# A change to a kernel

A Trainium2 kernel in raw Bass. Each change is traced through the code before it is run; then its result is given, and at the end why.

## The inputs

From the reference program:

~~~python
kernel_name = 'mk_xattn_ffn_d2_seqx_r4_fa2ed1'
~~~

The reference program's inputs, by name, type and shape:

~~~text
x: float32 [4, 1024, 256]
ctx_768: float32 [4, 77, 192]
mask_BxS2_bk0: bool [4, 77]
mask_BxS2_bf1: bool [4, 77]
L0_xattn_ln_x_g: float32 [192]
L0_xattn_ln_x_b: float32 [192]
L0_xattn_ln_l_g: float32 [256]
L0_xattn_ln_l_b: float32 [256]
L0_xattn_qn_g: float32 [64]
L0_xattn_kn_g: float32 [64]
L0_xattn_Wq: float32 [256, 256]
L0_xattn_Wkv: float32 [512, 192]
L0_xattn_Wlkv: float32 [512, 256]
L0_xattn_Wo: float32 [256, 256]
L0_xattn_bo: float32 [256]
L0_ffn_router_w: float32 [8, 256]
L0_ffn_w1: float32 [8, 1024, 256]
L0_ffn_b1: float32 [8, 1024]
L0_ffn_w2: float32 [8, 256, 1024]
L0_ffn_b2: float32 [8, 256]
L1_xattn_Wq: float32 [256, 256]
L1_xattn_Wk: float32 [192, 256]
L1_xattn_Wv: float32 [192, 256]
L1_xattn_Wo: float32 [256, 256]
L1_ffn_gate_w: float32 [256, 8]
L1_ffn_w1: float32 [8, 256, 512]
L1_ffn_w2: float32 [8, 256, 512]
L1_ffn_w3: float32 [8, 512, 256]
~~~

## The kernel

This version passes the check below. Parts that the changes do not touch are left out, as marked.

~~~python
from contextlib import ExitStack
import concourse.bass as bass
from concourse import mybir
F32 = mybir.dt.float32
F16 = mybir.dt.float16
I32 = mybir.dt.int32
U32 = mybir.dt.uint32
U8 = mybir.dt.uint8
ALU = mybir.AluOpType
ACT = mybir.ActivationFunctionType
AX = mybir.AxisListType
P = 128
B = 4
S = 1024
T = B * S // P
TB = S // P
D = 256
DC = 192
M = 77
# ... lines 20 to 27 left out
E = 8
F0, F1 = 1024, 512
WS = 64.0
# ... lines 31 to 35 left out
    def sb(self, name, shape, dt=F32):
        return self.stack.enter_context(self.nc.sbuf_tensor(name, shape, dt))
    def ps(self, name, shape, dt=F32):
        return self.stack.enter_context(self.nc.psum_tensor(name, shape, dt))
    def sem(self, name):
        handle = self.nc.alloc_semaphore(name=name)
        self.own.append(handle)
        return handle
# ... lines 44 to 49 left out
def setup(nc, mem, g):
    g.x = mem.sb("x_sb", [P, T, D])
    g.ident = mem.sb("ident", [P, P])
    g.ident16 = mem.sb("ident16", [P, P], F16)
    g.ones = mem.sb("ones", [P, P])
    g.neghalf = mem.sb("neghalf", [P, 64])
    g.ctxT = mem.sb("ctxT", [P, 2, B, MP])
    g.stats = mem.sb("stats", [P, T, 6])
    g.mean = mem.sb("mean", [P, T])
# ... lines 59 to 76 stand in the diff
        m = Mem(nc, st)
        ctx = m.sb("ctx", [M, B, DC])
# ... lines 79 to 84 left out
        rstd = m.sb("rstd_c", [M, B])
# ... lines 86 to 101 left out
        v_step, p_step = m.sem("c_v_step"), m.sem("c_p_step")
        t_done, ev, kv_done, sq_done = m.sem("c_t_done"), m.sem("c_ev"), m.sem("c_kv"), m.sem("c_sq")
        x_step, ld_next = m.sem("c_x"), m.sem("ld_next")
        hi_done, kt_done, kt_ev = m.sem("c_hi"), m.sem("c_ktd"), m.sem("c_ktev")
# ... lines 106 to 122 left out
        def _(act):
# ... lines 124 to 138 left out
            act.activation(lnT[:, 0], tr[:, 2, 0:B * M].rearrange("p (b m) -> p b m", b=B), ACT.Identity,
                           bias=bx[:, 0:1], scale=gx[:, 0:1]).then_inc(ev, 1)
            act.activation(lnT[0:DC - P, 1], tr[0:DC - P, 3, 0:B * M].rearrange("p (b m) -> p b m", b=B),
                           ACT.Identity, bias=bx[0:DC - P, 1:2], scale=gx[0:DC - P, 1:2]).then_inc(ev, 1)
            act.wait_ge(kv_done, 1)
            act.activation(sq[:], kv[:, :, 0:D], ACT.Square).then_inc(sq_done, 1)
            act.copy(g.vctx[:], kv[:, :, D:2 * D]).then_inc(sq_done, 1)
            act.wait_ge(v_step, 16)
            act.copy(khl[:, :, 0:3:2, :], kn[:].rearrange("p (h o) d -> p h o d", o=1).to_broadcast([M, B * H0, 2, HD0])
                     ).then_inc(hi_done, 1)
            act.wait_ge(kt_done, 1)
            t16 = tr[:].bitcast(F16)
            for n in range(4):
                act.copy(g.kctx[:, n // 2, (n % 2) * 8:(n % 2) * 8 + 8, 0:M],
                         t16[:, n, 0:8 * MP].rearrange("p (h m) -> p h m", h=8)[:, :, 0:M]).then_inc(kt_ev, 1)
# ... lines 154 to 169 stand in the diff
            pool.wait_ge(g.consts, 4)
            pool.wait_ge(v_step, 9)
            pool.tensor_tensor(rstd[:], ve[:], g.neghalf[0:M, 0:B], ALU.pow).then_inc(p_step, 1)
            pool.wait_ge(v_step, 15)
            pool.tensor_tensor(rn[:], ss[:], g.neghalf[0:M, 0:B * H0], ALU.pow).then_inc(p_step, 1)
# ... lines 175 to 181 stand in the diff
                if t0 == 0:
# ... lines 183 to 189 left out
            for b in range(B):
# ... lines 191 to 197 stand in the diff
            token_rows(0, T // 2)
            dve.wait_ge(sq_done, 1)
            dve.tensor_reduce(ss[:], sq[:].rearrange("p b (h d) -> p (b h) d", d=HD0), AX.X,
                              ALU.add).then_inc(v_step, 1)
            dve.wait_ge(v_step, 14)
            dve.tensor_scalar(ss[:], ss[:], 1.0 / HD0, RMS_EPS ** 2, ALU.mult, ALU.max).then_inc(v_step, 1)
# ... lines 204 to 210 stand in the diff
                              rn[:].rearrange("p (b h o) -> p b h o", b=B, o=1).to_broadcast([M, B, H0, HD0]),
                              ALU.mult).then_inc(v_step, 1)
            dve.wait_ge(ld_g, 16 * 7)
            dve.scalar_tensor_tensor(g.gain[:], gq[:], SCALE0, gk[:], ALU.mult, ALU.mult).then_inc(v_step, 1)
            dve.wait_ge(v_step, 17)
            dve.tensor_reduce(gabs[:], g.gain[:], AX.X, ALU.max, apply_absolute_value=True).then_inc(v_step, 1)
            dve.wait_ge(v_step, 18)
            dve.tensor_scalar(g.shift[:, B:B + 1], gabs[:], -float(HD0), None, ALU.mult).then_inc(v_step, 1)
            dve.tensor_scalar(g.shift[0:M, 0:B], mask[:], 1.0, -MASKED, ALU.subtract, ALU.mult).then_inc(v_step, 1)
            dve.wait_ge(v_step, 20)
            dve.tensor_scalar(g.shift[0:M, 0:B], g.shift[0:M, 0:B], g.shift[0:M, B:B + 1], None,
                              ALU.add).then_inc(v_step, 1)
            dve.wait_ge(hi_done, 1)
# ... lines 224 to 229 left out
            def turn(src, k0):
                for b in range(B):
                    pe.transpose(tr[:, k0, b * M:(b + 1) * M], src[:, b, 0:P], g.ident[0:M, 0:M])
                    last = pe.transpose(tr[0:DC - P, k0 + 1, b * M:(b + 1) * M], src[:, b, P:DC],
                                        g.ident[0:M, 0:M])
                last.then_inc(t_done, 1)
# ... lines 236 to 267 left out
def attention0(nc, g):
# ... lines 269 to 272 left out
    with ExitStack() as st:
# ... lines 274 to 297 left out
        sc = lo[:].rearrange("p (s j) q -> p s j q", s=2)
        po = [mid[:, i, :] for i in range(2)]
        pden = hi[:, 0, :]
        py = hi[:, 1, :].rearrange("p (c d) -> p c d", c=2)
        def y_bank(i):
            return py if i < 3 else pden.rearrange("p (c d) -> p c d", c=2)
        z_done, t1_done, e1_done, mm_done = m.sem("l_z"), m.sem("l_t1"), m.sem("l_e1"), m.sem("l_mm")
        sq_done, v_ev, ss_done, rn_done, qk_done = m.sem("l_sq"), m.sem("l_v"), m.sem("l_ss"), m.sem("l_rn"), m.sem("l_qk")
        hi_done, lo_done, t3_done, e3_act, e3_dve = m.sem("l_hi"), m.sem("l_lo"), m.sem("l_t3"), m.sem("l_e3a"), m.sem("l_e3v")
# ... lines 307 to 310 left out
        recycle(nc, g, m)
# ... lines 312 to 325 stand in the diff
        def pipeline(stages):
            for s in range(-1, TB + LAG):
                for stage, lag, start in stages:
# ... lines 329 to 335 left out
        def _(pe):
# ... lines 337 to 470 left out
            def high(first, l):
                t, i = first + l, l % 2
                act.wait_ge(n_done, t + 1)
                if l >= 2:
                    act.wait_ge(t3_done, t - 1)
                act.copy(hl[:, i, :, 0:3:2, :],
                         qk[:, i].rearrange("p (h o) d -> p h o d", o=1).to_broadcast([P, 2 * H0, 2, HD0])).then_inc(hi_done, 1)
# ... lines 478 to 536 left out
            def center(first, l):
                t, i = first + l, l % 2
                if l >= 2:
                    dve.wait_ge(t1_done, t - 1)
                dve.tensor_scalar(z[:, i:i + 1, :], g.x[:, bass.ds(t, 1), :], g.mean[:, bass.ds(t, 1)],
                                  g.rstd[:, bass.ds(t, 1)], ALU.subtract, ALU.mult).then_inc(z_done, 1)
# ... lines 543 to 561 left out
            def low(first, l):
                t, i = first + l, l % 2
                dve.wait_ge(hi_done, t + 1)
                dve.tensor_tensor(hl[:, i, :, 1, :], qk[:, i], hl[:, i, :, 0, :], ALU.subtract).then_inc(lo_done, 1)
# ... lines 566 to 607 left out
def hold(eng, g, sem, value):
    eng.wait_ge(sem, value)
    eng.wait_ge(g.consts, 4)
C = 2
# ... lines 612 to 682 stand in the diff
            pool.wait_ge(g.stat_steps, summed)
            for t0, t1 in ((0, 4), (4, T)):
                pool.tensor_tensor(g.rstd[:, t0:t1], stat_ve[:, t0:t1], g.neghalf[:, t0:t1], ALU.pow
# ... lines 686 to 856 stand in the diff
                last.then_inc(v_step, 1)
            dve.wait_ge(v_step, n[0])
            step(dve.tensor_scalar(cnti[:], l2[:, T - 1, :], float(C * P - 1), None, ALU.add))
            step(dve.tensor_scalar(cntj[:], cnti[:], (C * P).bit_length() - 1, None, ALU.logical_shift_right))
            step(dve.tensor_copy(cnt[:], cntj[:]))
# ... lines 862 to 894 stand in the diff
    NU = 8
    Q = 4
    HQ = NF // 2
    TAIL = 2 * ((NT - 2) // 2)
# ... lines 899 to 909 stand in the diff
        hh = m.sb(nm("hh"), [P, 2, NF, C * P], F16)
        hl = m.sb(nm("hl"), [P, 2, NF, C * P], F16)
        ysb = m.sb(nm("ysb"), [P, 2, C, D])
# ... lines 913 to 915 left out
        pz = [m.ps(nm(f"pzt{i}"), [P, 4, C * P], F16) for i in range(2)]
        ph = m.ps(nm("ph"), [P, Q, 2, C * P])
        py = [m.ps(nm(f"pyt{i}"), [P, 2, D]) for i in range(C)]
        ld = [m.sem(nm(f"zld{i}")) for i in range(2)]
        sto = [m.sem(nm(f"yst{i}")) for i in range(2)]
        t_done, zev = m.sem(nm("tt")), m.sem(nm("zev"))
        b1_ld, b2_ld, ybias = (m.sem_if(layer == 0, nm(n)) for n in ("b1_ld", "b2_ld", "yb"))
# ... lines 923 to 929 stand in the diff
        def expert_of(eng, i):
# ... lines 931 to 971 stand in the diff
                    for k in range(4):
                        last = pe.transpose(pz[s][:, k, c * P:(c + 1) * P], zt[:, s, c, k * P:(k + 1) * P], g.ident16[:])
                last.then_inc(t_done, 1)
# ... lines 975 to 1057 left out
                def high(q):
                    if layer == 0:
                        act.wait_ge(act_done, HQ * i + q + 1)
                    else:
                        act.wait_ge(g_done, HQ * i + q + 1)
                    if not early and q == 0:
                        act.wait_ge(dn_done, C * i - C)
                    src = gt if layer else h32
                    act.copy(hh[:, s, 2 * q:2 * q + 2, :], src[:, q % 2]).then_inc(hi_done, 1)
# ... lines 1067 to 1073 left out
        def _(dve):
# ... lines 1075 to 1079 left out
            def hidden(i, s, early):
                if layer:
                    for q in range(HQ):
                        if not (early and s == 0):
                            dve.wait_ge(lo_done, HQ * i + q - 1)
# ... lines 1085 to 1092 left out
                src = gt if layer else h32
                for q in range(HQ):
# ... lines 1095 to 1156 stand in the diff
    with ExitStack() as st:
        m = Mem(nc, st)
        wk = m.sb("wk1", [P, 2, D])
# ... lines 1160 to 1168 left out
        ld, pool_done, mm_done, v_step, v_ev = m.sem("k_ld"), m.sem("k_pool"), m.sem("k_mm"), m.sem("k_v"), m.sem("k_vev")
# ... lines 1170 to 1230 left out
def attention1(nc, g, at):
    R = 4
    LAG = 4
    SLOT = 4
    C = 4
# ... lines 1236 to 1242 left out
        sm = m.sb("sm1", [P, SLOT, H1])
# ... lines 1244 to 1251 left out
        rstd = m.sb("rstd1", [P, R])
# ... lines 1253 to 1256 left out
        z_done, t_done, zT_ev, q_done, q_ev = (m.sem("b_" + n) for n in ("z", "t", "zTev", "q", "qev"))
# ... lines 1258 to 1263 left out
        ld = [m.sem(f"b_ld{i}") for i in range(2)]
# ... lines 1265 to 1403 left out
            def center(base, c):
                t = base + c
                if c > 1:
                    dve.wait_ge(t_done, t - 1)
                i = c % R
                dve.wait_ge(root_done, t + 1)
                dve.tensor_scalar(z[:, c % 2:c % 2 + 1, :], g.x[:, bass.ds(t, 1), :], mv[:, i, 0:1],
                                  rstd[:, i:i + 1], ALU.subtract, ALU.mult).then_inc(z_done, 1)
# ... lines 1412 to 1487 left out
def program(nc, a, out):
    g = Names()
# ... lines 1490 to 1496 stand in the diff
        mem = Mem(nc, whole)
        setup(nc, mem, g)
        with ExitStack() as st:
# ... lines 1500 to 1506 stand in the diff
            g.bl = m.sb("bl", [P, 2])
# ... lines 1508 to 1511 left out
        wA = mem.sb("weights_a", [P, 2, E, 2 * F0], F16)
        def blocks(w, offset):
            return lambda part, e: w[:, part, bass.ds(e, 1), offset:offset + PIECE]
        def block_of(w, part, e, offset, n):
            return w[:, part, bass.ds(e, 1), offset:offset + n].rearrange("p o n -> p (o n)")
        def rows_of(w, k0, k):
            return lambda e: w[bass.ds(e, 1), k0 * P:(k0 + k) * P, :].rearrange("o (k p) f -> p (o k) f", p=P)
# ... lines 1519 to 1526 stand in the diff
        with ExitStack() as st:
            m = Mem(nc, st)
            at = Names()
# ... lines 1530 to 1535 left out
            attention1(nc, g, at)
        g.phase = "e1_"
# ... lines 1538 to 1545 stand in the diff
def kernel(**inputs):
# ... lines 1547 to 1555 left out
~~~

## The check

Each version is built for the chip and then run in the instruction-level simulator with its race detector on. The run must end, and the outputs must be finite and agree with the reference within bounds. A version can fail by a data race, a semaphore race, a deadlock, NaN or inf, wrong values, a read of memory that it has not written, or a refusal by the build. The simulator fills memory that was never written with NaN and refuses most reads of bytes that still belong to an earlier tile.

## Change 1, to the kernel above

~~~diff
--- before.py
+++ after.py
@@ -59,18 +59,15 @@
     g.rstd = mem.sb("rstd", [P, T])
     g.gain = mem.sb("gain", [P, HD0])
     g.shift = mem.sb("shift", [P, B + 1])
-    g.pos = mem.sb("pos", [P, T, 2], U32)
     g.expert = mem.sb("expert", [1, NT], I32)
-    g.ecol = mem.sb("ecol", [P, NT])
-    g.meta = mem.sb("meta", [P, T, 4])
+    g.slot_token = mem.sb("slot_token", [P, NT * C], U32)
+    g.slot_weight = mem.sb("slot_weight", [P, NT * C])
     g.cleared = mem.sem("cleared")
     g.marked = mem.sem("marked")
     g.x_in = mem.sem("x_in")
     g.consts = mem.sem("consts")
     g.stat_steps, g.stat_roots = mem.sem("stat_steps"), mem.sem("stat_roots")
     g.stat_seen, g.stat_runs = 0, 1
-    g.moved = [mem.sem(f"moved{i}") for i in range(4)]
-    g.moved_before = 0
     g.x_home = mem.sem("x_home")
 def attention0_inputs(nc, g, a):
     with ExitStack() as st:
@@ -154,16 +151,12 @@
             act.wait_ge(kt_ev, 4)
         @block.gpsimd
         def _(pool):
-            pool.memset(g.zeros[:], 0.0).then_inc(p_step, 1)
             pool.memset(g.blank[:], 0.0).then_inc(g.marked, 1)
             pool.memset(g.ident[:], 0.0).then_inc(p_step, 1)
             pool.memset(g.ident16[:], 0.0).then_inc(p_step, 1)
             pool.memset(g.ones[:], 1.0).then_inc(g.consts, 1)
             pool.memset(g.neghalf[:], -0.5).then_inc(g.consts, 1)
-            pool.wait_ge(p_step, 3)
-            marks = g.zeros[:, :, D:D + 1]
-            pool.iota(marks, pattern=[[P, C], [0, 1]], base=B * S, channel_multiplier=1,
-                      allow_small_or_imprecise_dtypes=True).then_inc(g.marked, 1)
+            pool.wait_ge(p_step, 2)
             for t in (g.ident, g.ident16):
                 pool.affine_select(out=t[:], in_=t[:], compare_op=ALU.not_equal, fill=1.0, base=0,
                                    pattern=[[-1, P]], channel_multiplier=1).then_inc(g.consts, 1)
@@ -175,7 +168,7 @@
             pool.wait_ge(g.stat_steps, 7)
             pool.tensor_tensor(g.rstd[:], tok_ve[:], g.neghalf[:, 0:T], ALU.pow).then_inc(g.stat_roots, 1)
             pool.wait_ge(g.stat_roots, 1)
-            pool.wait_ge(p_step, 5)
+            pool.wait_ge(p_step, 4)
         @block.vector
         def _(dve):
             def token_rows(t0, t1):
@@ -191,7 +184,7 @@
                 dve.bn_aggr(mv[:, b, :], stats[:, b, :]).then_inc(v_step, 1)
             dve.wait_ge(v_step, 8)
             dve.tensor_scalar(ve[:], mv[:, :, 1], LN_EPS, None, ALU.add).then_inc(v_step, 1)
-            dve.wait_ge(p_step, 4)
+            dve.wait_ge(p_step, 3)
             for b in range(B):
                 dve.tensor_scalar(zc[:, b, :], ctx[:, b, :], mv[:, b, 0:1], rstd[:, b:b + 1],
                                   ALU.subtract, ALU.mult).then_inc(v_step, 1)
@@ -204,7 +197,7 @@
             token_rows(T // 2, T)
             dve.wait_ge(x_step, T)
             summarise(dve, g, tmp, tok_ve, True)
-            dve.wait_ge(p_step, 5)
+            dve.wait_ge(p_step, 4)
             dve.wait_ge(sq_done, 2)
             dve.tensor_tensor(kn[:].rearrange("p (b h) d -> p b h d", b=B),
                               kv[:, :, 0:D].rearrange("p b (h d) -> p b h d", d=HD0),
@@ -312,14 +305,12 @@
         block = st.enter_context(nc.Block())
         @block.sync
         def _(sp):
-            sp.wait_ge(g.marked, 2)
-            for zs in g.zs:
-                for c in range(C):
-                    sp.dma_start(zs.rearrange("(n c p) d -> p n c d", p=P, c=C)[:, :, c, :],
-                                 g.zeros[:, c:c + 1, :].to_broadcast([P, NT, ROW // 2])).then_inc(g.cleared, 16)
+            sp.wait_ge(g.marked, 1)
             for spare in g.spare:
                 sp.dma_start(spare.rearrange("(c p) d -> p c d", p=P), g.blank[:]).then_inc(g.cleared, 16)
-            sp.wait_ge(g.cleared, 96)
+            sp.dma_start(g.zrows[B * S:B * S + SPARE, :].rearrange("(c p) d -> p c d", p=P), g.blank[:].bitcast(F16)
+                         ).then_inc(g.cleared, 16)
+            sp.wait_ge(g.cleared, 48)
         def rows(k):
             return P if k < TB else M
         LAG = 4
@@ -612,71 +603,96 @@
 NT = (2 * B * S + E * (C * P - 1)) // (C * P)
 SLOTS = NT * C * P
 PIECE = 1024
-ROW = 2 * D + 8
 SPARE = C * P
-def route(nc, g, layer, gate, first_pieces, last_pieces):
+def route(nc, g, layer, gate, weights):
     R = 4
-    GROUP = T // (E // 2)
-    assert len(first_pieces) == 2
-    late = [(src, dst, e) for src, dst in last_pieces for e in range(E)]
-    EACH = T // len(late)
-    NP = 2 * E
+    RINGS = (3, 2)
+    HELD = sum(RINGS)
+    COLS = 2 * T
+    WAYS = 8
+    pieces = [(src, dst, e) for src, dst in weights for e in range(E)]
+    at_tile = [t for t in range(T) if len(pieces) == T or t % 4 < 3]
+    assert len(at_tile) == len(pieces)
     with ExitStack() as st:
         m = Mem(nc, st)
         nm = g.name
         stat_tmp = m.sb(nm("stat_tmp"), [P, 4, T])
         stat_ve = m.sb(nm("stat_ve"), [P, T])
-        z = m.sb(nm("z"), [P, 4, D])
-        zr = m.sb(nm("zr"), [P, R, D])
-        zrow = m.sb(nm("zrow"), [P, R, ROW // 2])
-        zhl = zrow[:].bitcast(F16)
-        stage = m.sb(nm("stage"), [P, 4, PIECE])
+        z = m.sb(nm("z"), [P, R, D])
+        zhl = m.sb(nm("zhl"), [P, R, 2 * D], F16)
+        stage = m.sb(nm("stage"), [P, HELD, PIECE])
         zTs = m.sb(nm("zTs"), [P, 2, 2, P])
         gw = m.sb(nm("gw"), [P, 2, E])
         upper = m.sb(nm("upper"), [P, P])
         rev = m.sb(nm("rev"), [P, E])
         tiles = m.sb(nm("tiles"), [P, NT, E])
-        lg, l2, oh0, oh1, wk, wk2, ex = (m.sb(nm(f"r{i}"), [P, T, E]) for i in range(7))
-        m0, m1, r0, e1, sm, den, pf = (m.sb(nm(f"c{i}"), [P, T]) for i in range(7))
+        ecol = m.sb(nm("ecol"), [P, NT])
+        lanes = m.sb(nm("lanes"), [P, P])
+        blocks = m.sb(nm("blocks"), [P, NT * C])
+        spare = m.sb(nm("spare"), [P, NT * C])
+        ids = m.sb(nm("ids"), [P, 2, T])
+        lg, l2, oh0 = (m.sb(nm(f"r{i}"), [P, T, E]) for i in range(3))
+        oh1, wk, wk2, ex = (z[:, i, :].rearrange("p (t e) -> p t e", e=E) for i in range(4))
+        m0, m1, r0, e1, sm, den = (m.sb(nm(f"c{i}"), [P, T]) for i in range(6))
+        slot, lane, block_of, low8, token, share = (m.sb(nm(f"s{i}"), [P, 2, T]) for i in range(6))
+        sloti, lanei, low8i = (m.sb(nm(f"si{i}"), [P, 2, T], I32) for i in range(3))
         cnt, cumt, base = (m.sb(nm(f"e{i}"), [P, E]) for i in range(3))
         cnti, cntj = (m.sb(nm(f"ei{i}"), [P, E], I32) for i in range(2))
         pz = [m.ps(nm(f"pz{i}"), [P, 4, P]) for i in range(2)]
         plg = m.ps(nm("plg"), [P, 512])
         prk = m.ps(nm("prk"), [P, 512])
         ptot = m.ps(nm("ptot"), [P, 512])
+        pinv = m.ps(nm("pinv"), [P, 512])
+        lane_hot = [stage[:, i, :].rearrange("p (w l) -> p w l", w=WAYS) for i in range(2)]
+        apart = [stage[:, 2 + i, :].rearrange("p (w l) -> p w l", w=WAYS) for i in range(2)]
+        FIT = PIECE // (2 * NT * C)
+        def block_hot(c, n=2, half=0):
+            first = (2 * (c % FIT) + half) * NT * C
+            return stage[:, 4, first:first + n * NT * C]
         ld, z_done, hi_done, lo_done = m.sem(nm("ld")), m.sem(nm("z_")), m.sem(nm("hi")), m.sem(nm("lo"))
         t_done, ev, lg_done, p_step = m.sem(nm("t")), m.sem(nm("ev")), m.sem(nm("lg")), m.sem(nm("p"))
         v_step, ex_done, rk_done = m.sem(nm("v")), m.sem(nm("ex")), m.sem(nm("rk"))
-        meta_done = m.sem(nm("meta"))
-        w_ld = [m.sem(nm(f"w_ld{i}")) for i in range(4)]
-        w_hi, w_lo, zr_done = m.sem(nm("w_hi")), m.sem(nm("w_lo")), m.sem(nm("zr_"))
+        stored = [m.sem(nm(f"stored{i}")) for i in range(R)]
+        w_ld = [m.sem(nm(f"w_ld{i}")) for i in range(HELD)]
+        w_hi, w_lo_dve, w_lo_pool = m.sem(nm("w_hi")), m.sem(nm("w_lov")), m.sem(nm("w_lop"))
+        apart_done, lane_done, block_done, inv_done = (m.sem(nm(n)) for n in ("apart", "lane", "blk", "inv"))
         summed, roots = g.stat_seen + 7, g.stat_runs
         g.stat_runs += 2
-        sc, before = g.moved, g.moved_before
-        g.moved_before += 32 * (T // R)
         recycle(nc, g, m)
         block = st.enter_context(nc.Block())
+        def ring(j):
+            return RINGS[0] * (j % 2) + j // 2 % RINGS[j % 2]
+        def low_sem(j):
+            return w_lo_pool if j % 2 else w_lo_dve
+        NP = len(pieces)
         @block.sync
         def _(sp):
+            def fetch(j):
+                src, _, e = pieces[j]
+                r = ring(j)
+                if j // 2 >= RINGS[j % 2]:
+                    sp.wait_ge(low_sem(j), j // 2 - RINGS[j % 2] + 1)
+                sp.dma_start(stage[:, r:r + 1, :].rearrange("p o (k n) -> p (o k) n", k=src(0).shape[1]), src(e)
+                             ).then_inc(w_ld[r], 16)
+            def store(t):
+                sp.wait_ge(lo_done, t + 1)
+                sp.dma_start(g.zrows[t * P:(t + 1) * P, :], zhl[:, t % R, :]).then_inc(stored[t % R], 16)
             sp.dma_start(gw[:], gate.rearrange("(k p) e -> p k e", p=P)).then_inc(ld, 16)
+            for j in range(HELD):
+                fetch(j)
             for b in range(B):
                 sp.dma_start(g.rows[layer][b * S:(b + 1) * S, :].rearrange("(t p) d -> p t d", p=P),
                              g.x[:, b * TB:(b + 1) * TB, :]).then_inc(g.x_home, 16)
-            def fetch(n, early):
-                for r in range(4):
-                    src = first_pieces[r % 2][0]
-                    if not early:
-                        sp.wait_ge(w_lo, 4 * n - 4 + r + 1)
-                    sp.dma_start(stage[:, r:r + 1, :].rearrange("p o (k n) -> p (o k) n", k=src(0).shape[1]),
-                                 src(2 * n + r // 2)).then_inc(w_ld[r], 16)
-            fetch(0, True)
-            with sp.Fori(1, E // 2) as n:
-                fetch(n, False)
-            for j, (src, _, e) in enumerate(late):
-                r = j % 4
-                sp.wait_ge(w_lo, NP + j - 3)
-                sp.dma_start(stage[:, r:r + 1, :].rearrange("p o (k n) -> p (o k) n", k=src(0).shape[1]), src(e)
-                             ).then_inc(w_ld[r], 16)
+            n = HELD
+            for t in range(T):
+                store(t)
+                if n < NP and at_tile[n - HELD] < t:
+                    fetch(n)
+                    n += 1
+            for j in range(n, NP):
+                fetch(j)
+            for i in range(R):
+                sp.wait_ge(stored[i], 16 * (T // R))
             sp.wait_ge(g.x_home, 16 * B * (layer + 1))
         @block.gpsimd
         def _(pool):
@@ -686,171 +702,157 @@
                                    ).then_inc(g.stat_roots, 1)
             pool.affine_select(out=upper[:], in_=g.ones[:], compare_op=ALU.is_gt, fill=0.0, base=0,
                                pattern=[[1, P]], channel_multiplier=-1).then_inc(p_step, 1)
-            pool.iota(rev[:], pattern=[[-1, E]], base=E, channel_multiplier=0,
-                      allow_small_or_imprecise_dtypes=True).then_inc(p_step, 1)
-            pool.iota(tiles[:], pattern=[[1, NT], [0, E]], base=0, channel_multiplier=0,
-                      allow_small_or_imprecise_dtypes=True).then_inc(p_step, 1)
-            pool.iota(g.meta[:, :, 0:1], pattern=[[P, T], [0, 1]], base=0, channel_multiplier=1,
-                      allow_small_or_imprecise_dtypes=True).then_inc(p_step, 1)
-            pool.wait_ge(v_step, PLACED)
-            for t in range(T):
-                pool.wait_ge(lo_done, t + 1)
-                pool.wait_ge(meta_done, t + 1)
-                for k in range(2):
-                    pool.indirect_dma_start(g.zs[layer], bass.IndirectOffsetOnAxis(ap=g.pos[:, t, k:k + 1], axis=0),
-                                            zrow[:, t % R, :], None).then_inc(sc[t % R], 16)
-            for i in range(R):
-                pool.wait_ge(sc[i], before + 32 * (T // R))
+            for out, pattern, start, by_row in (
+                    (rev[:], [[-1, E]], E, 0), (tiles[:], [[1, NT], [0, E]], 0, 0), (lanes[:], [[1, P]], 0, 0),
+                    (blocks[:], [[P, NT * C]], 0, 0), (spare[:], [[0, NT], [P, C]], B * S, 1),
+                    (ids[:], [[0, 2], [P, T]], -B * S, 1)):
+                pool.iota(out, pattern=pattern, base=start, channel_multiplier=by_row,
+                          allow_small_or_imprecise_dtypes=True).then_inc(p_step, 1)
+            for j in range(1, NP, 2):
+                _, dst, e = pieces[j]
+                pool.wait_ge(w_hi, j + 1)
+                pool.scalar_tensor_tensor(dst(1, e), stage[:, ring(j):ring(j) + 1, :], WS, dst(0, e),
+                                          ALU.mult, ALU.subtract).then_inc(w_lo_pool, 1)
+            pool.wait_ge(w_lo_pool, NP // 2)
         @block.tensor
         def _(pe):
             pe.wait_ge(ld, 16)
-            def turn(t, i, early):
+            def turn(t):
                 pe.wait_ge(z_done, t + 1)
-                if not early:
+                if t >= 2:
                     pe.wait_ge(ev, t - 1)
                 for k in range(2):
-                    last = pe.transpose(pz[i % 2][:, k, :], z[:, i, k * P:(k + 1) * P], g.ident[:])
+                    last = pe.transpose(pz[t % 2][:, k, :], z[:, t % R, k * P:(k + 1) * P], g.ident[:])
                 last.then_inc(t_done, 1)
-            def logits(t, i):
+            def logits(t):
                 pe.wait_ge(ev, t + 1)
                 for k in range(2):
-                    last = pe.matmul(plg[:, bass.ds(t * E, E)], zTs[:, i, k, :], gw[:, k, :],
+                    last = pe.matmul(plg[:, t * E:(t + 1) * E], zTs[:, t % 2, k, :], gw[:, k, :],
                                      start=(k == 0), stop=(k == 1))
                 last.then_inc(lg_done, 1)
-            turn(0, 0, True)
-            for i in range(1, 4):
-                turn(i, i, i == 1)
-                logits(i - 1, (i - 1) % 2)
-            with pe.Fori(1, T // 4) as n:
-                for i in range(4):
-                    turn(4 * n + i, i, False)
-                    logits(4 * n + i - 1, (i - 1) % 2)
-            logits(T - 1, 1)
-            pe.wait_ge(p_step, 3)
+            turn(0)
+            for t in range(1, T):
+                turn(t)
+                logits(t - 1)
+            logits(T - 1)
+            pe.wait_ge(p_step, 7)
             pe.wait_ge(v_step, CHOSEN)
-            sel = wk[:].rearrange("p t e -> p (t e)")
+            sel = z[:, 1, :]
             pe.matmul(prk[:, 0:T * E], upper[:], sel, start=True, stop=True)
             pe.matmul(ptot[:, 0:T * E], g.ones[:], sel, start=True, stop=True).then_inc(rk_done, 1)
+            for c in range(COLS):
+                if c % WAYS == 0:
+                    pe.wait_ge(lane_done, c // WAYS + 1)
+                pe.wait_ge(block_done, 2 * c + 2)
+                pe.matmul(pinv[:, 0:2 * NT * C], lane_hot[c // WAYS % 2][:, c % WAYS, :], block_hot(c),
+                          start=(c == 0), stop=(c == COLS - 1)).then_inc(inv_done, 1)
         @block.scalar
         def _(act):
-            def copy_out(t, i, early):
+            def copy_out(t):
                 act.wait_ge(t_done, t + 1)
-                if not early:
+                if t >= 2:
                     act.wait_ge(lg_done, t - 1)
-                act.copy(zTs[:, i], pz[i][:, 0:2, :]).then_inc(ev, 1)
-            def high(r, loads, dst, e):
-                hold(act, g, w_ld[r], 16 * loads)
-                act.mul(dst(0, e), stage[:, r:r + 1, :], WS).then_inc(w_hi, 1)
-            def group(n, early):
-                for r in range(GROUP):
-                    copy_out(GROUP * n + r, r % 2, early and r < 2)
-                    if r % 2 == 0:
-                        high(r // 2, n + 1, first_pieces[r // 2 % 2][1], 2 * n + r // 4)
-            group(0, True)
-            with act.Fori(1, E // 2) as n:
-                group(n, False)
-            def scatter_high(t):
-                act.wait_ge(zr_done, t + 1)
+                act.copy(zTs[:, t % 2], pz[t % 2][:, 0:2, :]).then_inc(ev, 1)
+            def token_high(t):
                 if t >= R:
-                    act.wait_ge(sc[t % R], before + 32 * (t // R))
-                act.copy(zhl[:, t % R, 0:D], zr[:, t % R, :]).then_inc(hi_done, 1)
-            for t in range(R):
-                scatter_high(t)
+                    act.wait_ge(stored[t % R], 16 * (t // R))
+                act.copy(zhl[:, t % R, 0:D], z[:, t % R, :]).then_inc(hi_done, 1)
+            def weight_high(j):
+                _, dst, e = pieces[j]
+                act.wait_ge(w_ld[ring(j)], 16 * (j // 2 // RINGS[j % 2]) + 16)
+                act.mul(dst(0, e), stage[:, ring(j):ring(j) + 1, :], WS).then_inc(w_hi, 1)
+            n = 0
+            for t in range(T):
+                copy_out(t)
+                token_high(t)
+                if n < NP and at_tile[n] == t:
+                    weight_high(n)
+                    n += 1
             act.wait_ge(v_step, SHIFTED)
-            act.activation(ex[:], l2[:], ACT.Exp).then_inc(ex_done, 1)
+            act.activation(ex, l2[:], ACT.Exp).then_inc(ex_done, 1)
             act.activation(e1[:], sm[:], ACT.Exp).then_inc(ex_done, 1)
-            for t in range(T):
-                if t >= R:
-                    scatter_high(t)
-                if t % EACH == 0:
-                    j = t // EACH
-                    high(j % 4, E // 2 + j // 4 + 1, late[j][1], late[j][2])
+            act.wait_ge(p_step, 7)
+            act.wait_ge(w_lo_dve, (NP + 1) // 2)
+            act.wait_ge(v_step, LANES)
+            for s in range(COLS // WAYS):
+                if s >= 2:
+                    act.wait_ge(lane_done, s - 1)
+                for w in range(WAYS):
+                    c = s * WAYS + w
+                    last = act.activation(apart[s % 2][:, w, :], lanes[:], ACT.Abs,
+                                          bias=lane[:].rearrange("p k t -> p (k t)")[:, c:c + 1])
+                last.then_inc(apart_done, 1)
+                act.wait_ge(apart_done, s + 1)
+                if s >= 2:
+                    act.wait_ge(inv_done, WAYS * (s - 1))
+                act.activation(lane_hot[s % 2], apart[s % 2], ACT.Relu, bias=g.ones[:, 0:1], scale=-1.0
+                               ).then_inc(lane_done, 1)
         def over_e(x):
             return x.rearrange("p (t o) -> p t o", o=1).to_broadcast([P, T, E])
         def over_t(x, n=T, p=P):
             return x.rearrange("p (o e) -> p o e", o=1).to_broadcast([p, n, E])
         @block.vector
         def _(dve):
-            def center(t, i, early):
-                if not early:
-                    dve.wait_ge(t_done, t - 3)
-                dve.tensor_scalar(z[:, i:i + 1, :], g.x[:, bass.ds(t, 1), :], g.mean[:, bass.ds(t, 1)],
-                                  g.rstd[:, bass.ds(t, 1)], ALU.subtract, ALU.mult).then_inc(z_done, 1)
-            def weight_low(r, before, dst, e):
-                hold(dve, g, w_hi, before + 1)
-                dve.scalar_tensor_tensor(dst(1, e), stage[:, r:r + 1, :], WS, dst(0, e), ALU.mult, ALU.subtract
-                                         ).then_inc(w_lo, 1)
-            def group(n, final):
-                for r in range(0, GROUP, 2):
-                    weight_low(r // 2, 4 * n + r // 2, first_pieces[r // 2 % 2][1], 2 * n + r // 4)
-                    for i in range(4, 6):
-                        if not (final and r + i >= GROUP):
-                            center(GROUP * n + r + i, (r + i) % 4, False)
+            def center(t):
+                if t >= R:
+                    dve.wait_ge(t_done, t - R + 1)
+                dve.tensor_scalar(z[:, t % R, :], g.x[:, t, :], g.mean[:, t:t + 1], g.rstd[:, t:t + 1],
+                                  ALU.subtract, ALU.mult).then_inc(z_done, 1)
+            def token_low(t):
+                dve.wait_ge(hi_done, t + 1)
+                dve.tensor_tensor(zhl[:, t % R, D:2 * D], z[:, t % R, :], zhl[:, t % R, 0:D], ALU.subtract
+                                  ).then_inc(lo_done, 1)
+            def weight_low(j):
+                _, dst, e = pieces[j]
+                dve.wait_ge(w_hi, j + 1)
+                dve.scalar_tensor_tensor(dst(1, e), stage[:, ring(j):ring(j) + 1, :], WS, dst(0, e),
+                                         ALU.mult, ALU.subtract).then_inc(w_lo_dve, 1)
             summarise(dve, g, stat_tmp, stat_ve, False)
             dve.wait_ge(g.stat_roots, roots + 1)
-            for t in range(4):
-                center(t, t, True)
-            dve.wait_ge(g.stat_roots, roots + 2)
-            with dve.Fori(0, E // 2 - 1) as n:
-                group(n, False)
-            group(E // 2 - 1, True)
-            def low(t):
-                dve.wait_ge(hi_done, t + 1)
-                dve.tensor_tensor(zhl[:, t % R, D:2 * D], zr[:, t % R, :], zhl[:, t % R, 0:D], ALU.subtract
-                                  ).then_inc(lo_done, 1)
-            def scatter_rows(t):
-                if t >= R:
-                    dve.wait_ge(lo_done, t - R + 1)
-                dve.tensor_scalar(zr[:, t % R, :], g.x[:, t, :], g.mean[:, t:t + 1], g.rstd[:, t:t + 1],
-                                  ALU.subtract, ALU.mult).then_inc(zr_done, 1)
-                if t >= 1:
-                    low(t - 1)
-            def label(t):
-                if t >= R:
-                    dve.wait_ge(sc[t % R], before + 32 * (t // R))
-                dve.tensor_copy(zrow[:, t % R, D:D + 4], g.meta[:, t, :]).then_inc(meta_done, 1)
-            def late_piece(t):
-                if t % EACH == EACH - 1:
-                    j = t // EACH
-                    weight_low(j % 4, NP + j, late[j][1], late[j][2])
             for t in range(R):
-                scatter_rows(t)
+                if t == 1:
+                    dve.wait_ge(g.stat_roots, roots + 2)
+                center(t)
+            j = 0
+            for t in range(T):
+                token_low(t)
+                if t + R < T:
+                    dve.wait_ge(lo_done, t + 1)
+                    center(t + R)
+                if j < NP and at_tile[j] < t:
+                    weight_low(j)
+                    j += 2
+            for j in range(j, NP, 2):
+                weight_low(j)
             n = [0]
             def step(ins):
                 n[0] += 1
                 ins.then_inc(v_step, 1)
                 dve.wait_ge(v_step, n[0])
             dve.wait_ge(lg_done, T)
-            dve.wait_ge(p_step, 4)
+            dve.wait_ge(lo_done, T)
+            dve.wait_ge(p_step, 7)
             step(dve.tensor_copy(lg[:].rearrange("p t e -> p (t e)"), plg[:, 0:T * E]))
             for src, top, oh in ((lg, m0, oh0), (l2, m1, oh1)):
                 step(dve.tensor_reduce(top[:], src[:], AX.X, ALU.max))
-                step(dve.tensor_tensor(wk[:], src[:], over_e(top[:]), ALU.is_equal))
-                step(dve.tensor_tensor(wk2[:], wk[:], over_t(rev[:]), ALU.mult))
-                step(dve.tensor_reduce(r0[:], wk2[:], AX.X, ALU.max))
+                step(dve.tensor_tensor(wk, src[:], over_e(top[:]), ALU.is_equal))
+                step(dve.tensor_tensor(wk2, wk, over_t(rev[:]), ALU.mult))
+                step(dve.tensor_reduce(r0[:], wk2, AX.X, ALU.max))
                 step(dve.tensor_tensor(oh[:], over_t(rev[:]), over_e(r0[:]), ALU.is_equal))
                 if src is lg:
                     step(dve.scalar_tensor_tensor(l2[:].rearrange("p t e -> p (t e)"), oh0[:].rearrange("p t e -> p (t e)"),
                                                   MASKED, lg[:].rearrange("p t e -> p (t e)"), ALU.mult, ALU.add))
-            step(dve.tensor_tensor(wk[:], oh0[:], oh1[:], ALU.add))
+            step(dve.tensor_tensor(wk, oh0[:], oh1, ALU.add))
             assert n[0] == CHOSEN
             step(dve.tensor_tensor(l2[:], lg[:], over_e(m0[:]), ALU.subtract))
             step(dve.tensor_tensor(sm[:], m1[:], m0[:], ALU.subtract))
             assert n[0] == SHIFTED, n[0]
-            step(dve.tensor_tensor(wk2[:], oh0[:], over_t(rev[:]), ALU.mult))
-            step(dve.tensor_reduce(r0[:], wk2[:], AX.X, ALU.add))
-            step(dve.tensor_scalar(g.meta[:, :, 3], r0[:], -1.0, float(E), ALU.mult, ALU.add))
-            dve.wait_ge(ex_done, 2)
-            step(dve.tensor_reduce(den[:], ex[:], AX.X, ALU.add))
-            step(dve.tensor_scalar(den[:], den[:], 1e-9, 1.0, ALU.mult, ALU.add))
-            step(dve.tensor_tensor(den[:], den[:], e1[:], ALU.add))
-            step(dve.reciprocal(r0[:], den[:]))
-            step(dve.tensor_tensor(g.meta[:, :, 2], r0[:], e1[:], ALU.mult))
-            step(dve.tensor_tensor(g.meta[:, :, 1], r0[:], g.meta[:, :, 2], ALU.subtract))
             dve.wait_ge(rk_done, 1)
+            dve.wait_ge(ex_done, 1)
+            step(dve.tensor_reduce(den[:], ex, AX.X, ALU.add))
             tot = ptot[:, 0:T * E].rearrange("p (t e) -> p t e", e=E)
-            step(dve.tensor_copy(ex[:], tot))
-            step(dve.tensor_scalar(wk2[:], ex[:], 0.0, 1.0, ALU.mult, ALU.add))
+            step(dve.tensor_copy(ex, tot))
+            step(dve.tensor_scalar(wk2, ex, 0.0, 1.0, ALU.mult, ALU.add))
             for e in range(E):
                 last = dve.tensor_tensor_scan(l2[:, :, e], wk2[:, :, e], ex[:, :, e], 0.0, ALU.mult, ALU.add)
                 n[0] += 1
@@ -862,33 +864,44 @@
             step(dve.tensor_tensor_scan(cumt[:], wk2[:, 0, :], cnt[:], 0.0, ALU.mult, ALU.add))
             step(dve.tensor_tensor(base[:], cumt[:], cnt[:], ALU.subtract))
             step(dve.tensor_scalar(base[:], base[:], float(C * P), None, ALU.mult))
-            step(dve.tensor_tensor(l2[:], l2[:], ex[:], ALU.subtract))
+            step(dve.tensor_tensor(l2[:], l2[:], ex, ALU.subtract))
             step(dve.tensor_tensor(l2[:], l2[:], prk[:, 0:T * E].rearrange("p (t e) -> p t e", e=E), ALU.add))
             step(dve.tensor_tensor(l2[:], l2[:], over_t(base[:]), ALU.add))
             for k, oh in enumerate((oh0, oh1)):
-                step(dve.tensor_tensor(wk2[:], oh[:], l2[:], ALU.mult))
-                step(dve.tensor_reduce(pf[:], wk2[:], AX.X, ALU.add))
-                step(dve.tensor_copy(g.pos[:, :, k], pf[:]))
-            assert n[0] == PLACED, n[0]
+                step(dve.tensor_tensor(wk2, oh[:], l2[:], ALU.mult))
+                step(dve.tensor_reduce(slot[:, k, :], wk2, AX.X, ALU.add))
+            step(dve.tensor_copy(sloti[:], slot[:]))
+            step(dve.tensor_scalar(lanei[:], sloti[:], P - 1, None, ALU.bitwise_and))
+            step(dve.tensor_scalar(lane[:], lanei[:], -1.0, None, ALU.mult))
+            assert n[0] == LANES, n[0]
+            step(dve.tensor_tensor(block_of[:], slot[:], lane[:], ALU.add))
+            step(dve.tensor_scalar(low8i[:], sloti[:], C * P - 1, None, ALU.bitwise_and))
+            step(dve.tensor_scalar(low8[:], low8i[:], -1.0, None, ALU.mult))
+            step(dve.tensor_tensor(token[:], ids[:], low8[:], ALU.add))
+            dve.wait_ge(ex_done, 2)
+            step(dve.tensor_scalar(den[:], den[:], 1e-9, 1.0, ALU.mult, ALU.add))
+            step(dve.tensor_tensor(den[:], den[:], e1[:], ALU.add))
+            step(dve.reciprocal(share[:, 0, :], den[:]))
+            step(dve.tensor_tensor(share[:, 1, :], share[:, 0, :], e1[:], ALU.mult))
+            dve.wait_ge(w_lo_dve, (NP + 1) // 2)
+            dve.wait_ge(w_lo_pool, NP // 2)
+            flat = [x[:].rearrange("p k t -> p (k t)") for x in (block_of, token, share)]
+            for c in range(COLS):
+                if c >= FIT:
+                    dve.wait_ge(inv_done, c - FIT + 1)
+                for half in range(2):
+                    dve.tensor_scalar(block_hot(c, 1, half), blocks[:], flat[0][:, c:c + 1], flat[1 + half][:, c:c + 1],
+                                      ALU.is_equal, ALU.mult).then_inc(block_done, 1)
             step(dve.tensor_tensor(tiles[:], tiles[:], over_t(cumt[:], NT), ALU.is_ge))
-            step(dve.tensor_reduce(g.ecol[:], tiles[:], AX.X, ALU.add))
-            step(dve.tensor_scalar(g.ecol[:], g.ecol[:], float(E - 1), None, ALU.min))
-            step(dve.tensor_copy(g.expert[:], g.ecol[0:1, :]))
-            for t in range(T):
-                if t >= R:
-                    scatter_rows(t)
-                late_piece(t)
-                if t < R:
-                    label(t)
-                elif t > R:
-                    label(t - 1)
-            label(T - 1)
-            low(T - 1)
-            dve.wait_ge(lo_done, T)
-            dve.wait_ge(meta_done, T)
+            step(dve.tensor_reduce(ecol[:], tiles[:], AX.X, ALU.add))
+            step(dve.tensor_scalar(ecol[:], ecol[:], float(E - 1), None, ALU.min))
+            step(dve.tensor_copy(g.expert[:], ecol[0:1, :]))
+            dve.wait_ge(inv_done, COLS)
+            step(dve.tensor_tensor(g.slot_token[:], pinv[:, 0:NT * C], spare[:], ALU.add))
+            step(dve.tensor_copy(g.slot_weight[:], pinv[:, NT * C:2 * NT * C]))
 CHOSEN = 13
 SHIFTED = 15
-PLACED = 49
+LANES = 42
 def experts(nc, g, a, layer):
     F = F0 if layer == 0 else F1
     NF = F // P
@@ -899,11 +912,7 @@
     with ExitStack() as st:
         m = Mem(nc, st)
         nm = g.name
-        zt32 = m.sb(nm("zt"), [P, 2, C, ROW // 2])
-        zt = zt32[:].bitcast(F16)
-        picked = m.sb(nm("picked"), [P, 2, C])
-        share = m.sb(nm("share"), [P, 2, C])
-        token = m.sb(nm("token"), [P, 2, C], U32)
+        zt = m.sb(nm("zt"), [P, 2, C, 2 * D], F16)
         zTs = m.sb(nm("zTt"), [P, 2, 4, C * P], F16)
         h32 = m.sb(nm("h32"), [P, 2, 2, C * P])
         gt = m.sb(nm("g32"), [P, 2, 2, C * P]) if layer else None
@@ -923,7 +932,6 @@
         g_done = m.sem_if(layer == 1, nm("gd"))
         up_done, act_done = m.sem(nm("up")), m.sem(nm("act"))
         hi_done, lo_done, dn_done, yev = m.sem(nm("hid")), m.sem(nm("lod")), m.sem(nm("dn")), m.sem(nm("yev"))
-        eq_done, meta_read = m.sem(nm("eq")), m.sem(nm("mr"))
         recycle(nc, g, m)
         block = st.enter_context(nc.Block())
         up_w, down_w = g.up_w, g.down_w
@@ -931,41 +939,40 @@
             return eng.value_load(g.expert[0:1, bass.ds(i, 1)], min_val=0, max_val=E - 1)
         @block.sync
         def _(sp):
-            zs = g.zs[layer].rearrange("(i c p) d -> p i c d", p=P, c=C)
-            def load(i, s, early):
-                if not early:
-                    sp.wait_ge(t_done, i - 1)
-                    sp.wait_ge(meta_read, 2 * i - 2)
-                sp.dma_start(zt32[:, s:s + 1], zs[:, bass.ds(i, 1)]).then_inc(ld[s], 16)
-            load(0, 0, True)
             if layer == 0:
                 sp.dma_start(b1[:], a["b1"]).then_inc(b1_ld, 16)
-            load(1, 1, True)
-            if layer == 0:
                 sp.dma_start(b2[:], a["b2"].partition_broadcast(P)).then_inc(b2_ld, 16)
-            with sp.Fori(1, NT // 2) as n:
-                for s in range(2):
-                    load(2 * n + s, s, False)
-            for i in range(2 * (NT // 2), NT):
-                load(i, i % 2, False)
+                sp.wait_ge(b1_ld, 16)
+                sp.wait_ge(b2_ld, 16)
         @block.gpsimd
         def _(pool):
+            def gather(i):
+                if i >= 2:
+                    pool.wait_ge(t_done, i - 1)
+                for c in range(C):
+                    at = bass.IndirectOffsetOnAxis(ap=g.slot_token[:, C * i + c:C * i + c + 1], axis=0)
+                    pool.indirect_dma_start(zt[:, i % 2, c, :], None, g.zrows, at).then_inc(ld[i % 2], 16)
             def add_rows(i):
                 s = i % 2
                 if i > 0:
                     pool.wait_ge(sto[1 - s], 16 * C * ((i + 1) // 2))
                 for c in range(C):
                     pool.wait_ge(yev, C * i + c + 1)
-                    pool.indirect_dma_start(g.rows[layer], bass.IndirectOffsetOnAxis(ap=token[:, s, c:c + 1], axis=0),
-                                            ysb[:, s, c, :], None, compute_op=ALU.add).then_inc(sto[s], 16)
+                    at = bass.IndirectOffsetOnAxis(ap=g.slot_token[:, C * i + c:C * i + c + 1], axis=0)
+                    pool.indirect_dma_start(g.rows[layer], at, ysb[:, s, c, :], None, compute_op=ALU.add
+                                            ).then_inc(sto[s], 16)
+            for i in range(3):
+                gather(i)
             for i in range(NT):
+                if i + 3 < NT:
+                    gather(i + 3)
                 add_rows(i)
             for i in range(2):
                 pool.wait_ge(sto[i], 16 * C * ((NT - i + 1) // 2))
         @block.tensor
         def _(pe):
             def turn(i, s, half, early):
-                pe.wait_ge(ld[s], 16 * half + 16)
+                pe.wait_ge(ld[s], 16 * C * half + 16 * C)
                 if not early:
                     pe.wait_ge(zev, i - 1)
                 for c in range(C):
@@ -1095,62 +1102,46 @@
                     dve.wait_ge(hi_done, HQ * i + q + 1)
                     dve.tensor_tensor(hl[:, s, 2 * q:2 * q + 2, :], src[:, q % 2], hh[:, s, 2 * q:2 * q + 2, :],
                                       ALU.subtract).then_inc(lo_done, 1)
-            def labels(i, s, half, early):
-                dve.wait_ge(ld[s], 16 * half + 16)
-                if not early:
-                    dve.wait_ge(sto[s], 16 * C * half)
-                meta = zt32[:, s, :, D:D + 4]
-                dve.scalar_tensor_tensor(picked[:, s, :], meta[:, :, 3], g.ecol[:, bass.ds(i, 1)], meta[:, :, 1],
-                                         ALU.is_equal, ALU.mult).then_inc(eq_done, 1)
-                dve.tensor_copy(token[:, s, :], meta[:, :, 0]).then_inc(meta_read, 1)
-                dve.wait_ge(eq_done, i + 1)
-                dve.tensor_tensor(share[:, s, :], picked[:, s, :], meta[:, :, 2], ALU.add).then_inc(meta_read, 1)
             def result(i, s, half, early):
                 if layer == 0:
                     if early:
                         dve.wait_ge(b2_ld, 16)
                     e = expert_of(dve, i)
-                dve.wait_ge(meta_read, 2 * i + 2)
                 if not early:
                     dve.wait_ge(sto[s], 16 * C * half)
                 for c in range(C):
+                    share = g.slot_weight[:, bass.ds(C * i + c, 1)]
                     if layer == 0:
                         hold(dve, g, dn_done, C * i + c + 1)
                         dve.scalar_tensor_tensor(ysb[:, s, c:c + 1, :], py[c][:, 0:1, :], 1.0 / WS,
                                                  b2[:, bass.ds(e, 1), :], ALU.mult, ALU.add).then_inc(ybias, 1)
                         dve.wait_ge(ybias, C * i + c + 1)
-                        dve.tensor_scalar(ysb[:, s, c, :], ysb[:, s, c, :], share[:, s, c:c + 1], None, ALU.mult
+                        dve.tensor_scalar(ysb[:, s, c, :], ysb[:, s, c, :], share, None, ALU.mult
                                           ).then_inc(yev, 1)
                     else:
                         dve.wait_ge(dn_done, C * i + c + 1)
-                        dve.tensor_scalar(ysb[:, s, c, :], py[c][:, 0, :], share[:, s, c:c + 1], 1.0 / WS,
+                        dve.tensor_scalar(ysb[:, s, c, :], py[c][:, 0, :], share, 1.0 / WS,
                                           ALU.mult, ALU.mult).then_inc(yev, 1)
             evacuate(0, 0, True)
             evacuate(1, 1, True)
             hidden(0, 0, True)
             hidden(1, 1, True)
-            labels(0, 0, 0, True)
-            labels(1, 1, 0, True)
             evacuate(2, 0, False)
             result(0, 0, 0, True)
             hidden(2, 0, False)
             evacuate(3, 1, False)
-            labels(2, 0, 1, False)
             result(1, 1, 0, True)
             with dve.Fori(1, TAIL // 2) as n:
                 for s in range(2):
                     i = 2 * n + s
                     hidden(i + 1, 1 - s, False)
                     evacuate(i + 2, s, False)
-                    labels(i + 1, 1 - s, n + s, False)
                     result(i, s, n, False)
             for i in range(TAIL, NT):
                 if i + 1 < NT:
                     hidden(i + 1, (i + 1) % 2, False)
                 if i + 2 < NT:
                     evacuate(i + 2, i % 2, False)
-                if i + 1 < NT:
-                    labels(i + 1, (i + 1) % 2, (i + 1) // 2, False)
                 result(i, i % 2, i // 2, False)
             dve.wait_ge(yev, C * NT)
 def attention1_context(nc, g, a, at):
@@ -1490,7 +1481,7 @@
     g.phase = "e0_"
     g.retired = []
     g.name = lambda x: g.phase + x
-    g.zs = [nc.dram_tensor(f"sorted_tokens{i}", [SLOTS, ROW // 2], F32, kind="Internal").ap() for i in range(2)]
+    g.zrows = nc.dram_tensor("token_parts", [B * S + SPARE, 2 * D], F16, kind="Internal").ap()
     g.rows = [nc.dram_tensor("token_rows", [B * S + SPARE, D], F32, kind="Internal").ap(), out]
     g.spare = [r[B * S:B * S + SPARE, :] for r in g.rows]
     with ExitStack() as whole:
@@ -1500,7 +1491,6 @@
             m = Mem(nc, st)
             g.kctx = m.sb("kctx", [P, 2, B * H0, MP], F16)
             g.vctx = m.sb("vctx", [M, B, D])
-            g.zeros = m.sb("zeros", [P, C, ROW // 2])
             g.blank = m.sb("blank", [P, C, D])
             g.wqkv = m.sb("wqkv", [P, 2, 3 * D])
             g.gl = m.sb("gl", [P, 2])
@@ -1519,8 +1509,8 @@
         with ExitStack() as st:
             wB = Mem(nc, st).sb("weights_b", [P, 2, E, (F0 // P) * D], F16)
             route(nc, g, 0, a["routerT"],
-                  [(rows_of(a["w1T"], k, 1), blocks(wA, k * F0)) for k in range(2)],
-                  [(rows_of(a["w2T"], 4 * k, 4), blocks(wB, k * PIECE)) for k in range(2)])
+                  [(rows_of(a["w1T"], k, 1), blocks(wA, k * F0)) for k in range(2)]
+                  + [(rows_of(a["w2T"], 4 * k, 4), blocks(wB, k * PIECE)) for k in range(2)])
             g.up_w = lambda part, e, k, f: block_of(wA, part, e, k * F0 + f * P, P)
             g.down_w = lambda part, e, f: block_of(wB, part, e, f * D, D)
             experts(nc, g, a, 0)
@@ -1538,8 +1528,8 @@
         with ExitStack() as st:
             w3 = Mem(nc, st).sb("weights_3", [P, 2, E, (F1 // P) * D], F16)
             route(nc, g, 1, a["gate"],
-                  [(rows_of(a["u1"], 0, 2), blocks(wA, 0)), (rows_of(a["u2"], 0, 2), blocks(wA, PIECE))],
-                  [(rows_of(a["u3"], 0, 4), blocks(w3, 0))])
+                  [(rows_of(a["u1"], 0, 2), blocks(wA, 0)), (rows_of(a["u2"], 0, 2), blocks(wA, PIECE)),
+                   (rows_of(a["u3"], 0, 4), blocks(w3, 0))])
             g.up_w = lambda part, e, k, f: block_of(wA, part, e, f // 4 * PIECE + k * F1 + f % 4 * P, P)
             g.down_w = lambda part, e, f: block_of(w3, part, e, f * D, D)
             experts(nc, g, a, 1)
~~~

### Trace

1. Hunks in order.
- Globals: `pos`, `ecol`, `meta`, `moved` go; `slot_token` (U32) and `slot_weight` [P, 78] come.
- Input phase: the `g.zeros` memset and the marks iota go; `p_step` targets drop by one.
- Attention 0 SP: clears two spares and `zrows` spare rows, `cleared` 48.
- `route`: `stage` has 5 slots, SP stores token parts, POOL takes odd weight pieces, DVE even ones; slots are inverted by matmul into `pinv`.
- `experts`: POOL gathers `zt` by `slot_token`; `labels` is gone; `ld` target is 32 per tile.
- `program`: `zrows` replaces `zs`; one weight list per layer.

2. Input phase counts. `p_step`: two memsets give 2, matching `pool.wait_ge(p_step, 2)`; the two pow instructions give 3 and 4, matching DVE's 3 and 4. `marked` receives 1 from the `blank` memset, and SP waits for 1. `cleared`: 2 spares and one `zrows` DMA give 48. `g.blank[:].bitcast(F16)` is [P, 2, 512], the shape of the rearranged `zrows` spare rows. Closed.

3. Constants. NT = (8192 + 2040)//256 = 39, so NT*C = 78, and T = 32. `p_step` in `route` is 1 affine_select plus 6 iotas = 7. `v_step`: 1 + 6 + 5 + 1 = 13 = CHOSEN, then 15 = SHIFTED. Next come den 16, ex 17, wk2 18, eight scans 26, cnti/cntj/cnt 29, cumt 30, base 31 and 32, l2 33 to 35, four slot steps 39, then sloti, lanei, lane = 42 = LANES. The assertion holds.

4. Does the store/fetch/center ring deadlock? SP at t=1 issues fetch(5), which waits `w_lo_pool` >= 1. POOL j=1 needs `w_hi` 2, which ACT gives at t=1 after `copy_out(1)` and `token_high(1)`; neither needs a store. fetch(8) at t=4 waits `w_lo_dve` >= 2, given by weight_low(2) on DVE at t=3. ACT's `token_high(t)` waits for store(t-4), and weight_high(t) for fetch(t), issued after store(t-4). At t=31, weight_high(31) needs fetch(31), issued after store(27). No cycle.

5. `z` aliasing: oh1, wk, wk2, ex are `z` slots 0 to 3. DVE waits `lg_done` T and `lo_done` T first, and lo follows `hi_done`, so PE, ACT and DVE reads of `z` are over. `sel = z[:, 1, :]` is read by PE after CHOSEN and not written again. ACT's Exp into `ex` is awaited before `den`. `center(t+R)` waits `t_done` t+1 and `lo_done` t+1. Closed.

6. Slot arithmetic. `lane` holds -(slot & 127), and `block_of` = slot + lane is 128 times the block, matching `blocks`. Token: ids − (slot & 255) + spare = t*P + p, since `spare` is 4096 + c*128 + p. An unused slot gets a spare row, distinct within one DMA. Weight: 1/den for the first choice and e1/den for the second, as before. `pinv` uses 156 columns in one bank; PSUM totals six banks. The one PSUM input per DVE instruction is legal.

7. `block_hot`: FIT = 1024 // 156 = 6, so six entries of `stage[:, 4]`. For c=6 DVE waits `inv_done` 1, so matmul 0 is finished. DVE waits both `w_lo_dve` 16 and `w_lo_pool` 16 before writing slot 4. Covered.

8. ACT's use of `stage`. `lane_hot` is slots 0 and 1; `apart` is `stage[:, 2 + i, :]`, slots 2 and 3. `ring(j)`: even j uses 0 to 2; odd j uses 3 + (j//2 % 2), slots 3 and 4. Slot 3 therefore holds POOL's pieces, the last in layer 0 being j=29 (j//2 = 14). Is POOL's read of it, `pool.scalar_tensor_tensor(dst(1, e), stage[:, ring(j):ring(j) + 1, :], ...)`, ordered before ACT's write into `apart[1]` at s=1?

9. ACT's waits beforehand: `act.wait_ge(p_step, 7)`, `act.wait_ge(w_lo_dve, (NP + 1) // 2)`, `act.wait_ge(v_step, LANES)`. None is on `w_lo_pool`. DVE's `dve.wait_ge(w_lo_pool, NP // 2)` comes after the LANES step, so 42 carries no such order. `p_step` 7 precedes POOL's pieces.

10. Does a load carry it indirectly? weight_high(31) waits for fetch(31), and that waits `w_lo_pool` >= 15 - 2 + 1 = 14, which covers j=1 to 27. Piece 29 is the fifteenth increment. At s=1 ACT waits only on `apart_done` 1, its own, before the Relu; `lane_done` and `inv_done` waits start at s=2. So nothing orders POOL's read of slot 3 for j=29 before ACT's s=1 Abs write. Layer 1 is alike: NP=24, last slot-3 piece j=21, fetch(23) waits 11 - 2 + 1 = 10, while j=21 is the eleventh.
POOL will probably have finished by then in time, but that is timing only: the engines synchronize only through semaphores, as the Trainium skill's architecture page states.

11. `experts`. gather(2) waits `t_done` 1, and PE turned tile 0 after `ld[0]` 32; each half adds 32, matching `16 * C * half + 16 * C`. gather(i+3) waits turn(i+1), which needs evacuations up to i-1 and not add_rows(i). The PE body around it is left out. add_rows keeps its `sto` wait on the previous tile. `share` is a dynamic [P, 1] SBUF column.

12. Space: `stage` grows 4 KiB and the new small tiles about 4 KiB, against `zr` 4 KiB, four [P, T, E] tiles and `meta`, `pos` gone; growth is about nil.

13. Ranking: the one fault found is the unordered WAR on `stage[:, 3]` between POOL's last slot-3 weight piece and ACT's `apart[1]` write. It exists on every schedule as a missing order and is met in layer 0's route. Values would likely come out right, so the expected failure is the detector reporting a data race.

Verdict before the run: it fails with a data race (chance of passing: 14 in 100).

### Result

The version was refused by the build.

~~~text
ValueError: I-3322: Engine Pool is invalid for TensorScalarPtr instruction. Must be DVE. A scalar_tensor_tensor runs only on the Vector engine (DVE), and the compiler refuses the program. Use nc.vector.scalar_tensor_tensor
  line 1544, in kernel: program(nc, views, out)
  line 1511, in program: route(nc, g, 0, a["routerT"],
  line 697, in route: @block.gpsimd
  line 714, in _: pool.scalar_tensor_tensor(dst(1, e), stage[:, ring(j):ring(j) + 1, :], WS, dst(0, e),
~~~

## Trying a fix

The build stops at line 714, reached from `route` for layer 0: `pool.scalar_tensor_tensor` becomes TensorScalarPtr, which is invalid on Pool. Change 1 put the odd weight pieces there; the even ones use the same builder on DVE, which is legal. The repair must form `stage * WS - dst(0, e)` with instructions that Pool accepts, and keep the split. ACT already reads each piece, so for odd ones it can scale `stage` in place, wait, and copy the high half; Pool then needs one `tensor_tensor`, which it already runs elsewhere. Steps 8 to 10 hold separately: piece 29, or 21 in layer 1, is read from slot 3 with no order before ACT's `apart[1]`. ACT must wait for `NP // 2` counts of `w_lo_pool`.

~~~diff
--- before.py
+++ after.py
@@ -656,4 +656,5 @@
         w_ld = [m.sem(nm(f"w_ld{i}")) for i in range(HELD)]
         w_hi, w_lo_dve, w_lo_pool = m.sem(nm("w_hi")), m.sem(nm("w_lov")), m.sem(nm("w_lop"))
+        w_scaled = m.sem(nm("w_sc"))
         apart_done, lane_done, block_done, inv_done = (m.sem(nm(n)) for n in ("apart", "lane", "blk", "inv"))
         summed, roots = g.stat_seen + 7, g.stat_runs
@@ -712,6 +713,6 @@
                 _, dst, e = pieces[j]
                 pool.wait_ge(w_hi, j + 1)
-                pool.scalar_tensor_tensor(dst(1, e), stage[:, ring(j):ring(j) + 1, :], WS, dst(0, e),
-                                          ALU.mult, ALU.subtract).then_inc(w_lo_pool, 1)
+                pool.tensor_tensor(dst(1, e), stage[:, ring(j):ring(j) + 1, :], dst(0, e), ALU.subtract
+                                   ).then_inc(w_lo_pool, 1)
             pool.wait_ge(w_lo_pool, NP // 2)
         @block.tensor
@@ -761,5 +762,11 @@
                 _, dst, e = pieces[j]
                 act.wait_ge(w_ld[ring(j)], 16 * (j // 2 // RINGS[j % 2]) + 16)
-                act.mul(dst(0, e), stage[:, ring(j):ring(j) + 1, :], WS).then_inc(w_hi, 1)
+                piece = stage[:, ring(j):ring(j) + 1, :]
+                if j % 2:
+                    act.mul(piece, piece, WS).then_inc(w_scaled, 1)
+                    act.wait_ge(w_scaled, j // 2 + 1)
+                    act.copy(dst(0, e), piece).then_inc(w_hi, 1)
+                else:
+                    act.mul(dst(0, e), piece, WS).then_inc(w_hi, 1)
             n = 0
             for t in range(T):
@@ -774,4 +781,5 @@
             act.wait_ge(p_step, 7)
             act.wait_ge(w_lo_dve, (NP + 1) // 2)
+            act.wait_ge(w_lo_pool, NP // 2)
             act.wait_ge(v_step, LANES)
             for s in range(COLS // WAYS):
~~~

Pool keeps the odd pieces with a legal two-input instruction, and multiplying by 64 first is exact for ordinary fp32 values. `w_hi` follows the scaling, and a refill still waits for `w_lo_pool`, so the slot stays owned. ACT's new wait ends at 16 or 12 and needs nothing that ACT issues later. One semaphore is added and no tile. The remaining risk is a later build refusal or a race that the early stop hid, likely in left-out lines. Chance of passing: 69 in 100.

The patched version passed the check.

The pass confirms that Pool accepts `tensor_tensor` with `ALU.subtract` on these operands, and that values and order satisfy the check; the patched version was not run on a chip. Both the refusal and the slot 3 order are mended, but no run tested the added `act.wait_ge(w_lo_pool, NP // 2)` alone. Odd pieces stay on Pool, except for the scaling, which ACT now does in an extra instruction. The wait counts one piece more than slot 3 needs.

## Why change 1 failed

The rule that decides, that scalar_tensor_tensor belongs to the Vector engine alone, comes from the message; no count, address or order enters into that refusal. Before the change `weight_low` issued the operation on `dve` for all pieces.

The second rule: a slot taken for a new use must wait for its last reader on another engine. The old code had no `apart` in `stage`, so its refill waits on `w_lo` sufficed.

On a chip. The build refuses this version, so no program exists and nothing reaches a chip.

The trace in hindsight. Step 8 came closest: it quoted the very instruction, asking only whether its read was ordered. Steps 4, 9 and 10 reckoned with the semaphore counts of that loop. All four assumed that Pool has the op; no step tested it. Step 6 checked operand legality only for DVE reads of PSUM.

The diff showed the warning: the removed `weight_low` issued this operation as `dve.scalar_tensor_tensor`, and every other use printed before the change is on `dve`. The Pool blocks printed there used memset, iota, affine_select, tensor_tensor and DMA.

The second fault, Pool's slot 3 read at j=29 against `apart[1]`, recounts correctly: fetch(31) waits for 14, and piece 29 is the fifteenth. Step 10 misplaces one wait: at s=1 no wait stands before the Abs write, and the Relu there waits for `apart_done` 2, while the wait for 1 belongs to s=0; its conclusion stands. No run showed the fault, since the build refuses first, and the patched version closes it with ACT's wait on `w_lo_pool`. Step 13's ranking of the race first was wrong, because a refusal by the build comes before any order is checked.

To carry over. When a change moves an instruction to another engine, check that this engine accepts that very instruction before checking order; here scalar_tensor_tensor moved from `dve` to `pool`, and the build allows it only on DVE.
